# Cross-attention with layer norms, then a top-two mixture-of-experts layer

A Trainium2 kernel in raw Bass, and a series of changes to it. Each change is traced through the code, then its result is given.

The kernel first runs masked cross-attention over B batches of four 128-row tiles, with a layer norm before it and another after it, and stores the normalised rows to `xn_dram` and the bias-added residual to `out`. It then routes each token to two experts, gathers slot tiles of rows, multiplies them through `w_in` and `w_out` in four chunks, and scatter-adds the gated results into `out`. Most matmul operands (not those of `logits`) are split into a high and a low part, and three passes on `pe` sum their products in PSUM. `sp` loads raw data, `act`, `dve` and `pool` split, normalise and evacuate it, and `pool` also issues the gathers and scatter-adds. The engines are ordered only by semaphores that count finished steps, by one each or by 16 for a DMA, some of them seeded at the start so that the first waits pass.

## The inputs

The reference program's inputs, by name, type and shape:

~~~text
x: float32 [4, 512, 512]
ctx_2048: float32 [4, 512, 512]
mask_BxS2_bk0: bool [4, 512]
L0_ffn_router_weight: float32 [8, 512]
L0_ffn_w_in: float32 [8, 2048, 512]
L0_ffn_w_out: float32 [8, 512, 1024]
L0_ffn_bias: float32 [512]
~~~

## The kernel

This version passes the check below. Parts that the changes do not touch are left out, as marked.

~~~python
from contextlib import ExitStack
import concourse.bass as bass
from concourse import mybir
P = 128
F32 = mybir.dt.float32
F32R = mybir.dt.float32r
F16 = mybir.dt.float16
I32 = mybir.dt.int32
ALU = mybir.AluOpType
ACT = mybir.ActivationFunctionType
AX = mybir.AxisListType.X
TOP_K = 2
HI, LO = 0, 1
PASSES = ((HI, HI), (HI, LO), (LO, HI))
CHUNKS = 4
LN_EPS = 1e-5
NEG = -1e30
LOWEST = -3.0e38
def xattn_moe_kernel(nc, x, ctx_rows, ctx_cols, mask, router_cols, w_in, w_out, bias, out):
    T, D = x.shape
    B, M, _ = ctx_rows.shape
    E = router_cols.shape[1]
    KD = D // P
    KM = M // P
    TT = T // P
    TB = TT // B
    WI = w_in.shape[3]
    WO = w_out.shape[3]
    CF = WI // KD
    CG = CF // 2
    KS = CG // P
    SLOT_TILES = (TOP_K * T - E) // P + E
    ST1 = SLOT_TILES + 1
    SCALE = float(D) ** -0.5
    assert T % P == 0 and D == 512 and M == 512 and KS == 2 and TB == 4 and WO == KS * D
    xn_dram = nc.dram_tensor("xn_rows", (T, D), F32, kind="Internal").ap()
    with ExitStack() as ctx:
        def sb(name, shape, dt=F32):
            return ctx.enter_context(nc.sbuf_tensor(name, shape, dt))
        def sem(name):
            return ctx.enter_context(nc.semaphore(name))
        def sems(name, n):
            return [sem(f"{name}{i}") for i in range(n)]
        resid = sb("resid", [P, TT, D])
        win = sb("win", [P, 2, CHUNKS, WI], F32R)
# ... lines 46 to 49 left out
        rowsT = [sb(f"rowsT{i}", [P, 2, KD, P], F32R) for i in range(2)]
        work = sb("work", [P, 2, D])
        probs = sb("probs", [P, 2, D])
        gT = [sb(f"gT{i}", [P, 2, KS, P], F32R) for i in range(2)]
# ... lines 54 to 85 left out
        CTXW = 2 * 2 * KD * M
        def ctx_part(par, kind, part, k):
            off = kind * 2 * KD * M + part * KD * M + k * M
            return win_flat[:, bass.ds(par * CTXW + off, M)]
        probsT = [wout_flat[:, i * 2 * M:(i + 1) * 2 * M].rearrange("p (h k q) -> p h k q", h=2, k=KM)
                  for i in range(2)]
        MASK_AT = 4 * M
        mask_neg = wout_flat[:, MASK_AT:MASK_AT + 2 * M]
        ones_r = wout_flat[:, MASK_AT + 2 * M:MASK_AT + 2 * M + P]
        silus = [work[:, 0, i * CG:(i + 1) * CG] for i in range(2)]
        gated = [work[:, 1, i * CG:(i + 1) * CG] for i in range(2)]
        hot = resid[:].rearrange("p t d -> p (t d)")
        CT = TOP_K * TT
        lane_hot = hot[:, 0:CT * P].rearrange("p (q l) -> p q l", l=P)
        tile_hot = hot[:, CT * P:CT * (P + 3 * ST1)].rearrange("p (q i l) -> p q i l", i=3, l=ST1)
        tables = work[:].rearrange("p h d -> p (h d)").rearrange("p (i e t) -> p i e t", e=E, t=TT)
        (logits_et, both_et, before_et, upto_et, top1_et, top2_et, eq_et, _) = (tables[:, i, :, :] for i in range(8))
        small = rows[:, 1, 0:P]
        small_plan = rows[:, 1, P:P + E * ST1]
        plan_f = probs[0:1, 1, 0:7 * ST1].rearrange("p (i t) -> p i t", i=7)
        ctx_raw = [raw_in[:, 2, :].rearrange("p (k m) -> p k m", k=KD),
                   raw_in[:, 3, :].rearrange("p (k m) -> p k m", k=KD)]
        rows2 = raw_out[:, 0, :].rearrange("p (j d) -> p j d", j=2)
        rows2T = raw_out[:, 1, :].rearrange("p (j k q) -> p j k q", j=2, k=KD)
        mask_i = raw_out[:, 2, 0:M].bitcast(I32)
        bias_bc = raw_out[:, 3, M:2 * M]
        bank = [ctx.enter_context(nc.psum_tensor(f"bank{i}", [P, 512], F32)) for i in range(8)]
        b_rowsT = bank[0:2]
        b_scores = bank[2:4]
        b_probsT, b_rows2T, b_read, b_logits = bank[4:8]
        b_h = bank[0:4]
        b_gT = bank[4:6]
        b_xT, b_y = bank[6:8]
        x_in, x_rest, ctxT_in, ctxR_in, mask_in, router_in, bias_in = (sem(n) for n in (
            "x_in", "x_rest", "ctxT_in", "ctxR_in", "mask_in", "router_in", "bias_in"))
        consts = sem("consts")
        stats, rs_in, rs_sqrt, rs_step, rstd_ready = (sem(n) for n in ("stats", "rs_in", "rs_sqrt", "rs_step", "rstd_ready"))
        rows_ready, rowsT_done, rowsT_hi, rowsT_lo = (sem(n) for n in ("rows_ready", "rowsT_done", "rowsT_hi", "rowsT_lo"))
        ctx_hi, ctx_ready = sems("ctx_hi", 2), sems("ctx_ready", 2)
        mask_done = sem("mask_done")
        scores_done, maxed, negmax, exp_done = (sem(n) for n in ("scores_done", "maxed", "negmax", "exp_done"))
        probsT_done, probsT_hi, probsT_lo, read_done = (sem(n) for n in ("probsT_done", "probsT_hi", "probsT_lo", "read_done"))
        norm_step, resid_done, mv2_done = sem("norm_step"), sem("resid_done"), sem("mv2_done")
        xn_stored = sems("xn_stored", 2)
        rows2_ready, rows2T_done, rows2T_copied, logits_done, biased, out_based = (
            sem(n) for n in ("rows2_ready", "rows2T_done", "rows2T_copied", "logits_done", "biased", "out_based"))
        route, gate_exp, chosen, counts_done, onehots, token_sum, tokens_ready, plan_ready = (
            sem(n) for n in ("route", "gate_exp", "chosen", "counts_done", "onehots", "token_sum", "tokens_ready", "plan_ready"))
        raw_sem = sems("raw", CHUNKS)
        win_hi, win_ready, wout_hi, wout_ready = (sems(n, CHUNKS) for n in ("win_hi", "win_ready", "wout_hi", "wout_ready"))
        idx_ready, gathered, xT_done, xT_hi, xT_ready = (sem(n) for n in ("idx_ready", "gathered", "xT_done", "xT_hi", "xT_ready"))
        h_ready, silu_done, g_done, gT_done, gT_hi, gT_ready = (
            sem(n) for n in ("h_ready", "silu_done", "g_done", "gT_done", "gT_hi", "gT_ready"))
        y_part, y_copied, idx_to_ready, y_added = sem("y_part"), sem("y_copied"), sem("idx_to_ready"), sem("y_added")
        order = sem("order")
        x_tiles = x.rearrange("(n p) d -> p n d", p=P)
        out_tiles = out[0:T, :].rearrange("(n p) d -> p n d", p=P)
        xn_tiles = xn_dram.rearrange("(n p) d -> p n d", p=P)
        def at(tensor, i):
            return tensor[:, bass.ds(i, 1), :].rearrange("p o d -> p (o d)")
        def col(tensor, i):
            return tensor[:, bass.ds(i, 1)]
        block = ctx.enter_context(nc.Block())
        def ctx_pieces(b, j, last=False):
            pieces = []
            if not last:
                pieces.append((0, b + 1, j))
            if j < TB // 2:
                pieces.append((1, b, j + KM // 2))
            elif not last:
                pieces.append((1, b + 1, j - TB // 2))
            return pieces
        @block.sync
        def _(sp):
            def load_ctx(kind, b):
                src = (ctx_cols, ctx_rows)[kind]
                sp.dma_start(ctx_raw[kind], src[bass.ds(b, 1), :, :].rearrange("o (k p) m -> p (o k) m", p=P)).then_inc(
                    (ctxT_in, ctxR_in)[kind], 16)
            def load_mask(b):
                sp.dma_start(mask_i, mask[bass.ds(b, 1), :].to_broadcast((P, M))).then_inc(mask_in, 16)
            def load_win(c, e, **kw):
                sp.dma_start(raw_in[:, c, :], w_in[bass.ds(e, 1), c, :, :].rearrange("o p w -> (o p) w"), **kw).then_inc(raw_sem[c], 16)
            def load_wout(c, e, **kw):
                sp.dma_start(raw_out[:, c, :], w_out[bass.ds(e, 1), c, :, :].rearrange("o p w -> (o p) w"), **kw).then_inc(raw_sem[c], 16)
            def store_batch(b):
                for j in range(TB):
                    n = TB * b + j
                    sp.wait_ge(rows2_ready, n + 1)
                    sp.sem_inc(order, 1)
                    sp.dma_start(at(xn_tiles, n), rows2[:, j % 2, :]).then_inc(xn_stored[j % 2], 16)
                sp.wait_ge(biased, TB * b + TB)
                sp.sem_inc(order, 1)
                sp.dma_start(out_tiles[:, bass.ds(TB * b, TB), :], resid[:, bass.ds(TB * b, TB), :]).then_inc(out_based, 16)
            for p in range(2):
                sp.sem_inc(xn_stored[p], 16)
            sp.dma_start(resid[:, 0:TB, :], x_tiles[:, 0:TB, :]).then_inc(x_in, 16)
            load_ctx(0, 0)
            load_mask(0)
            load_ctx(1, 0)
            sp.dma_start(resid[:, TB:TT, :], x_tiles[:, TB:TT, :]).then_inc(x_rest, 16)
            sp.dma_start(router[:], router_cols.rearrange("(k p) e -> p k e", p=P)).then_inc(router_in, 16)
            sp.dma_start(bias_bc, bias.to_broadcast((P, D))).then_inc(bias_in, 16)
            for c in (0, 1):
                load_win(c, 0)
            def batch(b, first=False, last=False):
                if not last:
                    sp.wait_ge(ctx_ready[0], KD * b + KD)
                    sp.sem_inc(order, 1)
                    load_ctx(0, b + 1)
                    sp.wait_ge(mask_done, 2 * b + 2)
                    sp.sem_inc(order, 1)
                    load_mask(b + 1)
                    sp.wait_ge(ctx_ready[1], KM * b + KM)
                    sp.sem_inc(order, 1)
                    load_ctx(1, b + 1)
                if not first:
                    store_batch(b - 1)
            batch(0, first=True)
            with sp.Fori(1, B - 1) as b:
                batch(b)
# ... lines 206 to 215 left out
            sp.wait_ge(mask_done, 2 * B)
            for c in range(CHUNKS):
                sp.wait_ge(raw_sem[c], 16)
                load_wout(c, 0)
            sp.wait_ge(plan_ready, 1)
            first = sp.snap(sp.value_load(plan[0:1, 0, 0:1], min_val=0, max_val=E - 1))
            for c in range(CHUNKS):
                sp.wait_ge(win_ready[c], 1)
                sp.wait_ge(wout_ready[c], 1)
                sp.sem_inc(order, 1)
                load_win(c, first, cond=(first != 0))
                load_wout(c, first, cond=(first != 0))
            with sp.Fori(0, SLOT_TILES) as t:
                live = sp.snap(sp.value_load(plan[0:1, 3, bass.ds(t, 1)], min_val=0, max_val=1))
                with sp.If(live != 0):
                    wanted = sp.snap(sp.value_load(plan[0:1, 2, bass.ds(t, 1)], min_val=0, max_val=1))
                    e = sp.snap(sp.value_load(nxt[0:1, bass.ds(t, 1)], min_val=0, max_val=E - 1))
                    split = sp.snap(t + 2)
                    for c in range(CHUNKS):
                        sp.wait_ge(wout_ready[c], split)
                        sp.sem_inc(order, 1)
                        sp.wait_ge(h_ready, 4 * t + c + 1)
                        sp.sem_inc(order, 1)
                        load_win(c, e, cond=(wanted != 0))
                        load_wout(c, e, cond=(wanted != 0))
            used = sp.snap(sp.value_load(in_use[0:1, 0:1], min_val=1, max_val=SLOT_TILES))
            loads = sp.snap(32 * used + 64)
            sp.wait_ge(y_added, 16 * used + 16)
            sp.sem_inc(order, 1)
            for c in range(CHUNKS):
                sp.wait_ge(raw_sem[c], loads)
                sp.sem_inc(order, 1)
        @block.gpsimd
        def _(pool):
            pool.memset(ones[:], 1.0).then_inc(consts, 1)
            pool.memset(work[:, 0, :], 0.0).then_inc(consts, 1)
            pool.memset(mask_neg.bitcast(F32), 0.0).then_inc(consts, 1)
            pool.memset(ones_r.bitcast(F32), 1.0).then_inc(consts, 1)
            pool.memset(not_first[:], 1.0).then_inc(consts, 1)
            pool.wait_ge(consts, 5)
            pool.dma_start(out[T:T + P, :], work[:, 0, :]).then_inc(y_added, 16)
            pool.affine_select(ident[:], ones[:], pattern=[[-1, P]], compare_op=ALU.is_equal, fill=0.0,
                               base=0, channel_multiplier=1).then_inc(consts, 1)
            pool.affine_select(earlier[:], ones[:], pattern=[[1, P]], compare_op=ALU.is_gt, fill=0.0,
                               base=0, channel_multiplier=-1).then_inc(consts, 1)
            pool.memset(not_first[:, :, 0:1], 0.0).then_inc(consts, 1)
            for dst, pattern, base, per_partition in (
                    (lane_ids, [[1, P]], 0, 0), (falling, [[-1, E]], E, 0), (tile_starts, [[P, TT]], 0, 0),
                    (token_ids, [[P, TT]], 1, 1), (spare_row, [[0, 1]], T + 1, 1)):
                pool.iota(dst[:], pattern=pattern, base=base, channel_multiplier=per_partition,
                          allow_small_or_imprecise_dtypes=True).then_inc(consts, 1)
            def ctx_lo(kind, b, k):
                pool.wait_ge(ctx_hi[kind], KD * b + k + 1)
                pool.sem_inc(order, 1)
                pool.tensor_tensor(ctx_part(b % 2, kind, LO, k), ctx_raw[kind][:, k, :],
                                   ctx_part(b % 2, kind, HI, k), ALU.subtract).then_inc(ctx_ready[kind], 1)
            def add_bias(b, j):
                n = TB * b + j
                pool.wait_ge(rows2_ready, n + 1)
                pool.sem_inc(order, 1)
                pool.tensor_tensor(at(resid, n), at(resid, n), bias_bc, ALU.add).then_inc(biased, 1)
            def batch(b, first=False, last=False):
                for j in range(TB):
                    for piece in ctx_pieces(b, j, last):
                        ctx_lo(*piece)
                if not first:
                    for j in range(TB):
                        add_bias(b - 1, j)
            for k in range(KD):
                ctx_lo(0, 0, k)
            for k in range(KM // 2):
                ctx_lo(1, 0, k)
            pool.wait_ge(bias_in, 16)
            batch(0, first=True)
            with pool.Fori(1, B - 1) as b:
# ... lines 291 to 294 left out
            def lo_of(kind, c):
                dst, raw = ((win, raw_in), (wout, raw_out))[kind]
                return pool.tensor_tensor(dst[:, LO, c, :], raw[:, c, :], dst[:, HI, c, :], ALU.subtract)
            def wout_lo(c, r, flag):
                with pool.If(flag != 0):
                    pool.wait_ge(wout_hi[c], r + 1)
                    lo_of(1, c).then_inc(wout_ready[c], 1)
                with pool.Else():
                    pool.wait_ge(wout_hi[c], r + 1)
                    pool.wait_ge(wout_ready[c], r)
                    pool.sem_inc(order, 1)
                    pool.tensor_copy(sink_pool[:, c:c + 1], ones[:, 0:1]).then_inc(wout_ready[c], 1)
            def gather(t):
                pool.wait_ge(idx_ready, t + 1)
                pool.sem_inc(order, 1)
                pool.indirect_dma_start(rows[:, 0, :], None, xn_dram,
                                        bass.IndirectOffsetOnAxis(idx[:], 0)).then_inc(gathered, 16)
            for c in range(CHUNKS):
                pool.wait_ge(win_hi[c], 1)
                lo_of(0, c).then_inc(win_ready[c], 1)
            for c in range(CHUNKS):
                pool.wait_ge(wout_hi[c], 1)
                lo_of(1, c).then_inc(wout_ready[c], 1)
            for p in range(2):
                pool.wait_ge(xn_stored[p], 16 * (TT // 2) + 16)
            pool.wait_ge(out_based, 16 * B)
            pool.wait_ge(y_added, 16)
            pool.wait_ge(tokens_ready, 1)
            pool.tensor_copy(idx[:], token_of[:, 0:1]).then_inc(idx_ready, 1)
            gather(0)
            pool.wait_ge(plan_ready, 1)
            changed = pool.snap(pool.value_load(plan[0:1, 1, 0:1], min_val=0, max_val=1))
            for c in range(CHUNKS - 1):
                wout_lo(c, 1, changed)
            def tile(t):
                this_changed = pool.snap(pool.value_load(plan[0:1, 1, bass.ds(t, 1)], min_val=0, max_val=1))
                next_changed = pool.snap(pool.value_load(plan[0:1, 1, bass.ds(t + 1, 1)], min_val=0, max_val=1))
                pool.wait_ge(gathered, 16 * t + 16)
                pool.tensor_copy(idx[:], col(token_of, t + 1)).then_inc(idx_ready, 1)
                pool.wait_ge(xT_done, t + 1)
                gather(t + 1)
                wout_lo(CHUNKS - 1, t + 1, this_changed)
                for c in range(CHUNKS - 1):
                    wout_lo(c, t + 2, next_changed)
                pool.wait_ge(y_added, 16 * t + 16)
                pool.tensor_copy(idx_to[:], col(target_of, t)).then_inc(idx_to_ready, 1)
                pool.wait_ge(idx_to_ready, t + 1)
                pool.wait_ge(y_copied, t + 2)
                pool.sem_inc(order, 1)
                pool.indirect_dma_start(out, bass.IndirectOffsetOnAxis(idx_to[:], 0), probs[:, 0, :], None,
                                        compute_op=ALU.add).then_inc(y_added, 16)
            with pool.Fori(0, SLOT_TILES) as t:
                live = pool.snap(pool.value_load(plan[0:1, 3, bass.ds(t, 1)], min_val=0, max_val=1))
                with pool.If(live != 0):
                    tile(t)
            used = pool.snap(pool.value_load(in_use[0:1, 0:1], min_val=1, max_val=SLOT_TILES))
            pool.wait_ge(gathered, 16 * used + 16)
        @block.tensor
        def _(pe):
            pe.sem_inc(rowsT_done, 2)
            pe.sem_inc(scores_done, 2)
            pe.sem_inc(probsT_done, 2)
# ... lines 357 to 360 left out
            pe.sem_inc(y_part, 2)
            pe.wait_ge(consts, 7)
            def transposes(dst, src, n):
                for k in range(n):
                    mm = pe.transpose(dst[:, k * P:(k + 1) * P], src[:, k * P:(k + 1) * P], ident[:])
                return mm
            def rows_turn(n, j):
                pe.wait_ge(rows_ready, n + 1)
                pe.wait_ge(rowsT_lo, n + 1)
                transposes(b_rowsT[j % 2], rows[:, j % 2, :], KD).then_inc(rowsT_done, 1)
# ... lines 371 to 384 left out
            def probs_turn(n, j):
                pe.wait_ge(exp_done, n + 3)
                pe.wait_ge(probsT_lo, n + 1)
                transposes(b_probsT, probs[:, j % 2, :], KM).then_inc(probsT_done, 1)
            def read(n, b, j):
                par = b % 2
                pe.wait_ge(ctx_ready[1], KM * b + KM)
                pe.wait_ge(probsT_lo, n + 2)
                pe.wait_ge(resid_done, n + 2)
                m = 0
                for k in range(KM):
                    for s, v in PASSES:
                        mm = pe.matmul(b_read[:], probsT[j % 2][:, s, k, :], ctx_part(par, 1, v, k),
                                       start=(m == 0), stop=(m == 3 * KM - 1))
                        m += 1
                mm.then_inc(read_done, 1)
            def rows2_turn(b, j):
                n = TB * b + j
                pe.wait_ge(rows2_ready, n + 1)
                pe.wait_ge(rows2T_copied, n + 1)
                transposes(b_rows2T, rows2[:, j % 2, :], KD).then_inc(rows2T_done, 1)
            def logits(b, j):
                n = TB * b + j
                pe.wait_ge(rows2T_copied, n + 2)
                for k in range(KD):
                    mm = pe.matmul(b_logits[:, bass.ds(n * E, E)], rows2T[:, j % 2, k, :], router[:, k, :],
                                   start=(k == 0), stop=(k == KD - 1))
                mm.then_inc(logits_done, 1)
            def slot(b, j, first=False, last=False):
# ... lines 414 to 429 left out
                if not first and j == 3:
                    logits(b - 1, 2)
                    rows2_turn(b - 1, 3)
                    logits(b - 1, 3)
            pe.wait_ge(router_in, 16)
            rows_turn(0, 0)
            for j in range(TB):
# ... lines 437 to 457 left out
            def x_turn(t):
                pe.wait_ge(gathered, 16 * t + 16)
                pe.wait_ge(xT_ready, t + 1)
                transposes(b_xT, rows[:, 0, :], KD).then_inc(xT_done, 1)
            def up(t, c):
                if c == 0:
                    pe.wait_ge(xT_ready, t + 2)
                pe.wait_ge(win_ready[c], t + 2)
                pe.wait_ge(g_done, 4 * t + c + 1)
                m = 0
                for k in range(KD):
                    for s, v in PASSES:
                        mm = pe.matmul(b_h[c][:], rowsT[0][:, s, k, :], win[:, v, c, k * CF:(k + 1) * CF],
                                       start=(m == 0), stop=(m == 3 * KD - 1))
                        m += 1
                mm.then_inc(h_ready, 1)
            def g_turn(t, c):
                pe.wait_ge(g_done, 4 * t + c + 5)
                pe.wait_ge(gT_ready, 4 * t + c + 1)
                transposes(b_gT[c % 2], gated[c % 2], KS).then_inc(gT_done, 1)
            def down(t, c):
                pe.wait_ge(gT_ready, 4 * t + c + 3)
                pe.wait_ge(wout_ready[c], t + 2)
                if c == 0:
                    pe.wait_ge(y_copied, t + 1)
                m = 0
                for k in range(KS):
                    for s, v in PASSES:
                        mm = pe.matmul(b_y[:], gT[c % 2][:, s, k, :], wout[:, v, c, k * D:(k + 1) * D],
                                       start=(c == 0 and m == 0), stop=(c == CHUNKS - 1 and m == 3 * KS - 1))
                        m += 1
                mm.then_inc(y_part, 1)
            def tile(t):
                up(t, 1)
                g_turn(t, 0)
                up(t, 2)
                g_turn(t, 1)
                down(t, 0)
                up(t, 3)
                g_turn(t, 2)
                down(t, 1)
                x_turn(t + 1)
                down(t, 2)
                g_turn(t, 3)
                up(t + 1, 0)
                down(t, 3)
# ... lines 504 to 506 left out
            with pe.Fori(0, SLOT_TILES) as t:
                live = pe.snap(pe.value_load(plan[0:1, 3, bass.ds(t, 1)], min_val=0, max_val=1))
                with pe.If(live != 0):
                    tile(t)
        @block.scalar
        def _(act):
            act.sem_inc(exp_done, 2)
            act.sem_inc(rows2T_copied, 1)
            def root(r, cols):
                act.wait_ge(rs_in, r + 1)
                act.activation(ve[:, 1, cols], ve[:, 0, cols], ACT.Sqrt).then_inc(rs_sqrt, 1)
            def ctx_hi_of(kind, b, k):
                act.wait_ge((ctxT_in, ctxR_in)[kind], 16 * b + 16)
                act.activation(ctx_part(b % 2, kind, HI, k), ctx_raw[kind][:, k, :], ACT.Copy).then_inc(ctx_hi[kind], 1)
            def split_ctx(b, j, first, last):
                for kind, of, k in ctx_pieces(b, j, last):
                    if kind == 0:
                        act.wait_ge(scores_done, TB * b + 2)
                    elif j >= 2:
                        act.wait_ge(read_done, TB * b + 2)
                    elif not first:
                        act.wait_ge(read_done, TB * b - TB + 2)
                    ctx_hi_of(kind, of, k)
            def rows_hi(n, j):
                act.wait_ge(rowsT_done, n + 3)
                act.wait_ge(scores_done, n + 1)
                act.activation(rowsT[j % 2][:, HI, :, :].rearrange("p k q -> p (k q)"), b_rowsT[j % 2][:], ACT.Copy).then_inc(rowsT_hi, 1)
            def exps(n, j):
                act.wait_ge(negmax, n + 1)
                act.wait_ge(probsT_done, n + 1)
                act.activation(probs[:, j % 2, :], b_scores[j % 2][:], ACT.Exp, bias=smax[:, j, 1:2], scale=SCALE,
                               accum_out=smax[:, j, 2:3]).then_inc(exp_done, 1)
            def probs_hi(n, j):
                act.wait_ge(probsT_done, n + 3)
                act.wait_ge(read_done, n + 1)
                act.activation(probsT[j % 2][:, HI, :, :].rearrange("p k q -> p (k q)"), b_probsT[:], ACT.Copy).then_inc(probsT_hi, 1)
            def normalise2(b, j):
                n = TB * b + j
                act.wait_ge(rstd_ready, 2 * b + 6)
                act.wait_ge(rows2T_done, n + 1)
                act.wait_ge(xn_stored[j % 2], 32 * b + 16 * (j // 2) + 16)
                act.activation(rows2[:, j % 2, :], at(resid, n), ACT.Identity, bias=shift2[:, j:j + 1],
                               scale=rstd[:, j:j + 1]).then_inc(rows2_ready, 1)
            def rows2_copy(b, j):
                n = TB * b + j
                act.wait_ge(rows2T_done, n + 3)
                act.wait_ge(logits_done, n + 1)
                act.activation(rows2T[:, j % 2, :, :].rearrange("p k q -> p (k q)"), b_rows2T[:], ACT.Copy).then_inc(rows2T_copied, 1)
            def slot(b, j, first=False, last=False):
                n = TB * b + j
                if not (last and j == TB - 1):
                    rows_hi(n + 1, j + 1)
                if j == 2:
                    root(b + 1, slice(TB, 2 * TB) if first else slice(0, TB) if last else slice(0, 2 * TB))
                if not first and j == 2:
                    normalise2(b - 1, 0)
# ... lines 563 to 599 left out
            def hi_of(kind, c):
                dst, raw = ((win, raw_in), (wout, raw_out))[kind]
                return act.activation(dst[:, HI, c, :], raw[:, c, :], ACT.Copy)
            def split(kind, c, r, flag, used=None):
                done = (win_hi, wout_hi)[kind][c]
                with act.If(flag != 0):
                    if used is not None:
                        act.wait_ge(*used)
                    act.wait_ge(raw_sem[c], 32 * r + 32)
                    hi_of(kind, c).then_inc(done, 1)
                with act.Else():
                    act.wait_ge(done, r)
                    act.copy(sink_act[:, kind * CHUNKS + c:kind * CHUNKS + c + 1], ones[:, 0:1]).then_inc(done, 1)
            def win_split(c, t, flag):
                split(0, c, t + 1, flag, (h_ready, 4 * t + c - 3))
            def wout_split(c, t, flag):
                split(1, c, t + 1, flag, (y_part, 4 * t + c - 1))
            def x_hi(t):
                act.wait_ge(xT_done, t + 1)
                act.activation(rowsT[0][:, HI, :, :].rearrange("p k q -> p (k q)"), b_xT[:], ACT.Copy).then_inc(xT_hi, 1)
            def silu(t, c):
                act.wait_ge(h_ready, 4 * t + c + 1)
                act.wait_ge(g_done, 4 * t + c + 3)
                act.activation(silus[c % 2], b_h[c][:, 0:CG], ACT.Silu).then_inc(silu_done, 1)
            def g_hi(t, c):
                act.wait_ge(gT_done, 4 * t + c + 3)
                act.wait_ge(y_part, 4 * t + c + 1)
                act.activation(gT[c % 2][:, HI, :, :].rearrange("p k q -> p (k q)"), b_gT[c % 2][:, 0:CG], ACT.Copy).then_inc(gT_hi, 1)
            def tile(t):
                silu(t, 1)
                g_hi(t, 0)
                next_changed = act.snap(act.value_load(plan[0:1, 1, bass.ds(t + 1, 1)], min_val=0, max_val=1))
                win_split(0, t + 1, next_changed)
                silu(t, 2)
                g_hi(t, 1)
                win_split(1, t + 1, next_changed)
                this_changed = act.snap(act.value_load(plan[0:1, 1, bass.ds(t, 1)], min_val=0, max_val=1))
                wout_split(CHUNKS - 1, t, this_changed)
                silu(t, 3)
                g_hi(t, 2)
                win_split(2, t + 1, next_changed)
                act.wait_ge(h_ready, 4 * t + 4)
                x_hi(t + 1)
                wout_split(0, t + 1, next_changed)
                g_hi(t, 3)
                silu(t + 1, 0)
                win_split(3, t + 1, next_changed)
                wout_split(1, t + 1, next_changed)
                wout_split(2, t + 1, next_changed)
# ... lines 649 to 654 left out
            act.wait_ge(plan_ready, 1)
            changed = act.snap(act.value_load(plan[0:1, 1, 0:1], min_val=0, max_val=1))
            split(0, 0, 1, changed)
            x_hi(0)
            for c in (1, 2, 3):
                split(0, c, 1, changed)
            silu(0, 0)
            for c in range(CHUNKS - 1):
                split(1, c, 1, changed)
            with act.Fori(0, SLOT_TILES) as t:
                live = act.snap(act.value_load(plan[0:1, 3, bass.ds(t, 1)], min_val=0, max_val=1))
                with act.If(live != 0):
                    tile(t)
        @block.vector
        def _(dve):
            dve.sem_inc(rowsT_lo, 2)
            dve.sem_inc(probsT_lo, 1)
            dve.sem_inc(resid_done, 2)
            dve.sem_inc(g_done, 4)
            dve.sem_inc(gT_ready, 2)
            dve.sem_inc(xT_ready, 1)
            dve.sem_inc(y_copied, 1)
            FIRST, SECOND, BOTH = slice(TB, 2 * TB), slice(0, TB), slice(0, 2 * TB)
            def stats1(b, js):
                for j in js:
                    n = TB * b + j
                    dve.bn_stats(bn1[:, j, :], at(resid, n)).then_inc(stats, 1)
                dve.wait_ge(stats, 2 * TB * b + 2 * js[0] + 2)
                if not (isinstance(b, int) and b == 0):
                    dve.wait_ge(rows_ready, TB * b - TB + js[-1] + 1)
                dve.sem_inc(order, 1)
                for j in js:
                    dve.bn_aggr(mvs[:, TB + j, :], bn1[:, j, :]).then_inc(stats, 1)
            def root_in(r, cols):
                dve.tensor_scalar(ve[:, 0, cols], mvs[:, cols, 1], LN_EPS, None, ALU.add).then_inc(rs_in, 1)
            def root_out(r, cols, second):
                n = cols
                dve.wait_ge(rs_sqrt, r + 1)
                dve.reciprocal(ve[:, 2, n], ve[:, 1, n]).then_inc(rs_step, 1)
                dve.wait_ge(rs_step, 4 * r + 1)
# ... lines 695 to 699 left out
                dve.wait_ge(rs_step, 4 * r + 4)
                dve.tensor_tensor(rstd[:, n], ve[:, 2, n], ve[:, 3, n], ALU.mult).then_inc(rstd_ready, 1)
                dve.wait_ge(rstd_ready, 2 * r + 1)
                if second:
                    dve.scalar_tensor_tensor(out=shift2[:], in0=mvs[:, 0:TB, 0], scalar=-1.0, in1=rstd[:, 0:TB],
                                             op0=ALU.mult, op1=ALU.mult).then_inc(rstd_ready, 1)
                    dve.wait_ge(rstd_ready, 2 * r + 2)
                else:
                    dve.sem_inc(rstd_ready, 1)
            def normalise(n, j):
                dve.wait_ge(rowsT_done, n + 1)
                dve.tensor_scalar(rows[:, j % 2, :], at(resid, n), mvs[:, TB + j, 0:1],
                                  rstd[:, TB + j:TB + j + 1], ALU.subtract, ALU.mult).then_inc(rows_ready, 1)
            def rows_lo(n, j):
                dve.wait_ge(rowsT_hi, n + 1)
                hl = rowsT[j % 2]
                dve.tensor_tensor(hl[:, LO, :, :].rearrange("p k q -> p (k q)"), b_rowsT[j % 2][:],
                                  hl[:, HI, :, :].rearrange("p k q -> p (k q)"), ALU.subtract).then_inc(rowsT_lo, 1)
            def mask_row(b):
                dve.wait_ge(mask_in, 16 * b + 16)
                dve.tensor_scalar(mask_neg[0:1, bass.ds((b % 2) * M, M)], mask_i[0:1, :], -1.0, -NEG / SCALE,
                                  ALU.add, ALU.mult).then_inc(mask_done, 1)
                dve.tensor_reduce(valid[:, bass.ds(b, 1)], mask_i, AX, ALU.max).then_inc(mask_done, 1)
            def row_max(n, j):
                dve.wait_ge(scores_done, n + 3)
                dve.tensor_reduce(smax[:, j, 0:1], b_scores[j % 2][:], AX, ALU.max).then_inc(maxed, 1)
                dve.wait_ge(maxed, n + 1)
                dve.tensor_scalar(smax[:, j, 1:2], smax[:, j, 0:1], -SCALE, None, ALU.mult).then_inc(negmax, 1)
            def probs_lo(n, j):
                dve.wait_ge(probsT_hi, n + 1)
                dve.tensor_tensor(probsT[j % 2][:, LO, :, :].rearrange("p k q -> p (k q)"), b_probsT[:],
                                  probsT[j % 2][:, HI, :, :].rearrange("p k q -> p (k q)"), ALU.subtract).then_inc(probsT_lo, 1)
            def residual(n, b, j):
# ... lines 733 to 740 left out
                dve.wait_ge(resid_done, n + 3)
                dve.sem_inc(order, 1)
                dve.bn_stats(bn2[:, j, :], at(resid, n)).then_inc(norm_step, 1)
                dve.wait_ge(norm_step, 3 * n + 3)
                dve.sem_inc(order, 1)
                dve.bn_aggr(mvs[:, j, :], bn2[:, j, :]).then_inc(mv2_done, 1)
            def slot(b, j, first=False, last=False):
# ... lines 748 to 759 left out
                if not last and j < 2:
                    if j == 0:
                        dve.wait_ge(x_rest, 16)
                        dve.sem_inc(order, 1)
                    stats1(b + 1, (2 * j, 2 * j + 1))
                if j == 1:
# ... lines 766 to 770 left out
                if j == 3 and not last:
                    mask_row(b + 1)
            dve.wait_ge(consts, 3)
            dve.wait_ge(x_in, 16)
            stats1(0, (0, 1))
            stats1(0, (2, 3))
# ... lines 777 to 796 left out
            steps = [0]
            def step(ins):
                ins.then_inc(route, 1)
                steps[0] += 1
                dve.wait_ge(route, steps[0])
            def by_expert(table):
                return table.rearrange("p e t -> p t e")
            def per_tile(a):
                return a.unsqueeze(1).to_broadcast((P, E, TT))
            def per_expert(a):
                return a.unsqueeze(2).to_broadcast((P, E, TT))
            def flat(a):
                return a.rearrange("p e t -> p (e t)")
            max1, max2, first1, first2, gate_sum = (small[:, i * TT:(i + 1) * TT] for i in range(5))
            n_tiles, ends, starts = (small[:, 5 * TT + i * E:5 * TT + (i + 1) * E] for i in range(3))
            dve.wait_ge(logits_done, TT + 2)
            dve.wait_ge(consts, 13)
            dve.wait_ge(y_added, 16)
            step(dve.tensor_copy(by_expert(logits_et), b_logits[:, 0:TT * E].rearrange("p (t e) -> p t e", e=E)))
            def pick(top, first, most):
                step(dve.tensor_reduce(most, by_expert(logits_et), AX, ALU.max))
                step(dve.tensor_tensor(eq_et, logits_et, per_tile(most), ALU.is_equal))
                step(dve.tensor_tensor(eq_et, eq_et, per_expert(falling[:]), ALU.mult))
                step(dve.tensor_reduce(first, by_expert(eq_et), AX, ALU.max))
                step(dve.tensor_tensor(top, per_expert(falling[:]), per_tile(first), ALU.is_equal))
            pick(top1_et, first1, max1)
            step(dve.tensor_scalar(eq_et, top1_et, 2.0, -1.0, ALU.mult, ALU.add))
            step(dve.scalar_tensor_tensor(out=logits_et, in0=eq_et, scalar=LOWEST, in1=logits_et, op0=ALU.mult, op1=ALU.min))
            pick(top2_et, first2, max2)
            step(dve.tensor_tensor(both_et, top1_et, top2_et, ALU.add))
            step(dve.tensor_tensor_scan(flat(upto_et), flat(not_first[:]), flat(both_et), 0.0, ALU.mult, ALU.add))
            dve.tensor_tensor(before_et, upto_et, both_et, ALU.subtract).then_inc(chosen, 1)
            dve.tensor_tensor(gate_in[:], max2, max1, ALU.subtract).then_inc(gate_exp, 1)
            dve.wait_ge(gate_exp, 2)
            step(dve.tensor_scalar(gate_sum, gate_out[:], 1.0, None, ALU.add))
# ... lines 832 to 850 left out
            def per_choice(a, n):
                return a.rearrange("p c t -> p (c t)").unsqueeze(2).to_broadcast((P, CT, n))
# ... lines 853 to 886 left out
            def win_lo(c, r, flag):
                with dve.If(flag != 0):
                    dve.wait_ge(win_hi[c], r + 1)
                    dve.tensor_tensor(win[:, LO, c, :], raw_in[:, c, :], win[:, HI, c, :], ALU.subtract).then_inc(win_ready[c], 1)
                with dve.Else():
                    dve.wait_ge(win_hi[c], r + 1)
                    dve.wait_ge(win_ready[c], r)
                    dve.tensor_copy(sink_dve[:, c:c + 1], ones[:, 0:1]).then_inc(win_ready[c], 1)
            def x_lo(t):
                dve.wait_ge(xT_hi, t + 1)
                dve.tensor_tensor(rowsT[0][:, LO, :, :].rearrange("p k q -> p (k q)"), b_xT[:],
                                  rowsT[0][:, HI, :, :].rearrange("p k q -> p (k q)"), ALU.subtract).then_inc(xT_ready, 1)
            def product(t, c):
                dve.wait_ge(silu_done, 4 * t + c + 1)
                dve.wait_ge(gT_done, 4 * t + c + 1)
                dve.tensor_tensor(gated[c % 2], b_h[c][:, CG:CF], silus[c % 2], ALU.mult).then_inc(g_done, 1)
            def g_lo(t, c):
                dve.wait_ge(gT_hi, 4 * t + c + 1)
                dve.tensor_tensor(gT[c % 2][:, LO, :, :].rearrange("p k q -> p (k q)"), b_gT[c % 2][:, 0:CG],
                                  gT[c % 2][:, HI, :, :].rearrange("p k q -> p (k q)"), ALU.subtract).then_inc(gT_ready, 1)
            def y_out(t):
                dve.wait_ge(y_part, 4 * t + CHUNKS + 2)
                dve.wait_ge(y_added, 16 * t + 16)
                dve.sem_inc(order, 1)
                dve.tensor_scalar(probs[:, 0, :], b_y[:], col(gate_of, t), None, ALU.mult).then_inc(y_copied, 1)
            def tile(t):
                next_changed = dve.snap(dve.value_load(plan[0:1, 1, bass.ds(t + 1, 1)], min_val=0, max_val=1))
                for c in (1, 2, 3):
                    product(t, c)
                    g_lo(t, c - 1)
                    win_lo(c - 1, t + 2, next_changed)
                x_lo(t + 1)
                g_lo(t, 3)
                product(t + 1, 0)
                y_out(t)
                win_lo(3, t + 2, next_changed)
            dve.wait_ge(plan_ready, 1)
            changed = dve.snap(dve.value_load(plan[0:1, 1, 0:1], min_val=0, max_val=1))
            win_lo(0, 1, changed)
            x_lo(0)
# ... lines 927 to 929 left out
            with dve.Fori(0, SLOT_TILES) as t:
                live = dve.snap(dve.value_load(plan[0:1, 3, bass.ds(t, 1)], min_val=0, max_val=1))
                with dve.If(live != 0):
                    tile(t)
def kernel(x, ctx_2048, mask_BxS2_bk0, L0_ffn_router_weight, L0_ffn_w_in, L0_ffn_w_out, L0_ffn_bias):
# ... lines 935 to 937 left out
    B, S, D = x.shape
    E, H = L0_ffn_w_out.shape[0], L0_ffn_w_out.shape[2]
    CG = H // CHUNKS
# ... lines 941 to 954 left out
    aps = [nc.dram_tensor(name, a.shape, mybir.dt.from_np(a.dtype), kind="ExternalInput").ap()
           for name, a in arrays.items()]
    out = nc.dram_tensor("out", (B * S + P, D), F32, kind="ExternalOutput").ap()
# ... lines 958 to 961 left out
~~~

## The check

Each version is built for the chip and then run in the instruction-level simulator with its race detector on. The run must end, and the outputs must be finite and agree with the reference within bounds. A version can fail by a data race (a PSUM bank conflict among them), a semaphore race, a deadlock, NaN or inf, wrong values, a read of memory that it has not written, or a refusal by the build. The simulator fills memory that was never written with NaN and refuses most reads of bytes that still belong to an earlier tile.

## Change 1, to the kernel above

~~~diff
--- before.py
+++ after.py
@@ -542,7 +542,7 @@
                 act.activation(probsT[j % 2][:, HI, :, :].rearrange("p k q -> p (k q)"), b_probsT[:], ACT.Copy).then_inc(probsT_hi, 1)
             def normalise2(b, j):
                 n = TB * b + j
-                act.wait_ge(rstd_ready, 2 * b + 6)
+                act.wait_ge(rstd_ready, 2 * b + 5)
                 act.wait_ge(rows2T_done, n + 1)
                 act.wait_ge(xn_stored[j % 2], 32 * b + 16 * (j // 2) + 16)
                 act.activation(rows2[:, j % 2, :], at(resid, n), ACT.Identity, bias=shift2[:, j:j + 1],
~~~

The change lowers the count of `rstd_ready` that `normalise2` waits for from `2 * b + 6` to `2 * b + 5`. Two things are to be checked: whether the `rstd` values that `normalise2` reads are those of its own batch at that count, and whether `root_out`'s write of `shift2` is ordered before `normalise2` reads it as its bias.

`slot` on `act` calls `root` with `b + 1` and, from the second batch on, `normalise2(b - 1, 0)` after it, so the second norm of batch b belongs to `root_out` with r = b + 2. Each `root_out` adds two to `rstd_ready`, which stands at 2r when it begins. The `tensor_tensor` that writes `rstd[:, n]` makes it 2(b + 2) + 1 = 2b + 5. The `rstd` values read at that count are therefore the ones just written for batch b.

The sixth count comes from the `scalar_tensor_tensor` with `out=shift2[:]`. `dve` starts that write after `dve.wait_ge(rstd_ready, 2 * r + 1)`, which is also 2b + 5. One count thus releases both the write of `shift2` on `dve` and the read `bias=shift2[:, j:j + 1]` on `act`.

The other two waits of `normalise2` count transposes on `pe` and stores on `sp`, and the write of `shift2` raises neither. For b = 0 both engines go at count 5 and nothing orders them: `act` can read a bias that is not yet written. This is a data race on `shift2`.

Verdict: it fails with a data race.

Result: the version failed with a data race.

~~~text
RaceCondition: Single-core race (core 0)
READ(shift2) without proper synchronization with prior op WRITE(shift2) which is DVE instruction #100, but this READ is only synchronized with DVE instructions through #99.
Prior Instruction I-3232 : DVE TensorScalarPtr wait:S[rstd_ready]>=R[DVE_tmp_3229] out=[dt.float32@shift2_set:[[4, 128], [1, 4]]] in=[dt.float32@mvs_set:[[16, 128], [2, 4]], -1, dt.float32@rstd_set:[[8, 128], [1, 4]]] op0=AluOpType.mult reverse0=False op1=AluOpType.mult reverse1=False apply_transpose=False is_tensor_scalar_addr=False is_scalar_tensor_tensor=True is_tensor_tensor_scan=False negate_second_output=False  update:S[rstd_ready]++1
[cut]
~~~

## Change 2, to the kernel above

This one passes the check and is taken as given; a later change starts from it.

~~~diff
--- before.py
+++ after.py
@@ -116,8 +116,8 @@
         b_h = bank[0:4]
         b_gT = bank[4:6]
         b_xT, b_y = bank[6:8]
-        x_in, x_rest, ctxT_in, ctxR_in, mask_in, router_in, bias_in = (sem(n) for n in (
-            "x_in", "x_rest", "ctxT_in", "ctxR_in", "mask_in", "router_in", "bias_in"))
+        x_in, x_rest, ctxT_in, ctxR_in, mask_in, router_in, bias_in, spare_zero = (sem(n) for n in (
+            "x_in", "x_rest", "ctxT_in", "ctxR_in", "mask_in", "router_in", "bias_in", "spare_zero"))
         consts = sem("consts")
         stats, rs_in, rs_sqrt, rs_step, rstd_ready = (sem(n) for n in ("stats", "rs_in", "rs_sqrt", "rs_step", "rstd_ready"))
         rows_ready, rowsT_done, rowsT_hi, rowsT_lo = (sem(n) for n in ("rows_ready", "rowsT_done", "rowsT_hi", "rowsT_lo"))
@@ -240,7 +240,7 @@
                         load_wout(c, e, cond=(wanted != 0))
             used = sp.snap(sp.value_load(in_use[0:1, 0:1], min_val=1, max_val=SLOT_TILES))
             loads = sp.snap(32 * used + 64)
-            sp.wait_ge(y_added, 16 * used + 16)
+            sp.wait_ge(y_added, 16 * used)
             sp.sem_inc(order, 1)
             for c in range(CHUNKS):
                 sp.wait_ge(raw_sem[c], loads)
@@ -336,7 +336,7 @@
                 wout_lo(CHUNKS - 1, t + 1, this_changed)
                 for c in range(CHUNKS - 1):
                     wout_lo(c, t + 2, next_changed)
-                pool.wait_ge(y_added, 16 * t + 16)
+                pool.wait_ge(y_added, 16 * t)
                 pool.tensor_copy(idx_to[:], col(target_of, t)).then_inc(idx_to_ready, 1)
                 pool.wait_ge(idx_to_ready, t + 1)
                 pool.wait_ge(y_copied, t + 2)
@@ -906,7 +906,7 @@
                                   gT[c % 2][:, HI, :, :].rearrange("p k q -> p (k q)"), ALU.subtract).then_inc(gT_ready, 1)
             def y_out(t):
                 dve.wait_ge(y_part, 4 * t + CHUNKS + 2)
-                dve.wait_ge(y_added, 16 * t + 16)
+                dve.wait_ge(y_added, 16 * t)
                 dve.sem_inc(order, 1)
                 dve.tensor_scalar(probs[:, 0, :], b_y[:], col(gate_of, t), None, ALU.mult).then_inc(y_copied, 1)
             def tile(t):
~~~

## Change 3, on top of change 2

~~~diff
--- before.py
+++ after.py
@@ -185,6 +185,8 @@
             sp.dma_start(resid[:, TB:TT, :], x_tiles[:, TB:TT, :]).then_inc(x_rest, 16)
             sp.dma_start(router[:], router_cols.rearrange("(k p) e -> p k e", p=P)).then_inc(router_in, 16)
             sp.dma_start(bias_bc, bias.to_broadcast((P, D))).then_inc(bias_in, 16)
+            sp.wait_ge(consts, 2)
+            sp.dma_start(out[T:T + P, :], work[:, 0, :]).then_inc(spare_zero, 16)
             for c in (0, 1):
                 load_win(c, 0)
             def batch(b, first=False, last=False):
@@ -230,10 +232,9 @@
                 with sp.If(live != 0):
                     wanted = sp.snap(sp.value_load(plan[0:1, 2, bass.ds(t, 1)], min_val=0, max_val=1))
                     e = sp.snap(sp.value_load(nxt[0:1, bass.ds(t, 1)], min_val=0, max_val=E - 1))
-                    split = sp.snap(t + 2)
                     for c in range(CHUNKS):
-                        sp.wait_ge(wout_ready[c], split)
-                        sp.sem_inc(order, 1)
+                        sp.wait_ge(wout_ready[c], t + 2)
+                        sp.wait_ge(win_ready[c], t + 2)
                         sp.wait_ge(h_ready, 4 * t + c + 1)
                         sp.sem_inc(order, 1)
                         load_win(c, e, cond=(wanted != 0))
@@ -253,7 +254,6 @@
             pool.memset(ones_r.bitcast(F32), 1.0).then_inc(consts, 1)
             pool.memset(not_first[:], 1.0).then_inc(consts, 1)
             pool.wait_ge(consts, 5)
-            pool.dma_start(out[T:T + P, :], work[:, 0, :]).then_inc(y_added, 16)
             pool.affine_select(ident[:], ones[:], pattern=[[-1, P]], compare_op=ALU.is_equal, fill=0.0,
                                base=0, channel_multiplier=1).then_inc(consts, 1)
             pool.affine_select(earlier[:], ones[:], pattern=[[1, P]], compare_op=ALU.is_gt, fill=0.0,
@@ -318,7 +318,7 @@
             for p in range(2):
                 pool.wait_ge(xn_stored[p], 16 * (TT // 2) + 16)
             pool.wait_ge(out_based, 16 * B)
-            pool.wait_ge(y_added, 16)
+            pool.wait_ge(spare_zero, 16)
             pool.wait_ge(tokens_ready, 1)
             pool.tensor_copy(idx[:], token_of[:, 0:1]).then_inc(idx_ready, 1)
             gather(0)
@@ -811,7 +811,7 @@
             n_tiles, ends, starts = (small[:, 5 * TT + i * E:5 * TT + (i + 1) * E] for i in range(3))
             dve.wait_ge(logits_done, TT + 2)
             dve.wait_ge(consts, 13)
-            dve.wait_ge(y_added, 16)
+            dve.wait_ge(spare_zero, 16)
             step(dve.tensor_copy(by_expert(logits_et), b_logits[:, 0:TT * E].rearrange("p (t e) -> p t e", e=E)))
             def pick(top, first, most):
                 step(dve.tensor_reduce(most, by_expert(logits_et), AX, ALU.max))
~~~

The change moves the zeroing store of `out`'s spare rows from `pool` to `sp`, counted on `spare_zero` instead of `y_added`, and adds a `win_ready` wait to `sp`'s reload loop. Two things are to be checked: whether `work[:, 0, :]` is zeroed once `consts` reaches 2, and whether each `y_added` wait covers every earlier scatter-add with the count starting from zero.

`pool` issues `pool.memset(ones[:], 1.0)` and then `pool.memset(work[:, 0, :], 0.0)`, each adding one to `consts`. Every GpSimd core finishes its share of one instruction before starting the next, and an instruction completes when all eight cores have, so completions keep program order. At count 2 `work[:, 0, :]` is zero. These memsets wait for nothing, so `sp` is not held up. `spare_zero` at 16 means that the store has landed; `pool` waits for that before `gather(0)` and `dve` before writing `logits_et` into `work`.

`y_added` now starts at 0 and gains 16 per scatter-add. `pool.wait_ge(y_added, 16 * t)` needs tiles 0 to t - 1 complete, and scatter-add t is issued after it, so two never fill one count. `y_out(t)` waits for the same 16t before writing `probs[:, 0, :]`. `sp` ends on `16 * used`, 16 for each tile in use.

The added `win_ready` wait blocks nothing new: `up(t, c)` waits for `win_ready[c]` at t + 2 before its matmuls raise `h_ready` to 4t + c + 1, which `sp` awaits anyway.

Verdict: it passes the check.

Result: the version passed the check.

## Change 4, on top of change 3

~~~diff
--- before.py
+++ after.py
@@ -232,16 +232,18 @@
                 with sp.If(live != 0):
                     wanted = sp.snap(sp.value_load(plan[0:1, 2, bass.ds(t, 1)], min_val=0, max_val=1))
                     e = sp.snap(sp.value_load(nxt[0:1, bass.ds(t, 1)], min_val=0, max_val=E - 1))
+                    split = sp.snap(t + 2)
                     for c in range(CHUNKS):
-                        sp.wait_ge(wout_ready[c], t + 2)
-                        sp.wait_ge(win_ready[c], t + 2)
-                        sp.wait_ge(h_ready, 4 * t + c + 1)
+                        h = sp.snap(4 * t + c + 1)
+                        sp.wait_ge(wout_ready[c], split)
+                        sp.wait_ge(win_ready[c], split)
+                        sp.wait_ge(h_ready, h)
                         sp.sem_inc(order, 1)
                         load_win(c, e, cond=(wanted != 0))
                         load_wout(c, e, cond=(wanted != 0))
             used = sp.snap(sp.value_load(in_use[0:1, 0:1], min_val=1, max_val=SLOT_TILES))
             loads = sp.snap(32 * used + 64)
-            sp.wait_ge(y_added, 16 * used)
+            sp.wait_ge(y_added, 16 * used + 16)
             sp.sem_inc(order, 1)
             for c in range(CHUNKS):
                 sp.wait_ge(raw_sem[c], loads)
@@ -336,7 +338,7 @@
                 wout_lo(CHUNKS - 1, t + 1, this_changed)
                 for c in range(CHUNKS - 1):
                     wout_lo(c, t + 2, next_changed)
-                pool.wait_ge(y_added, 16 * t)
+                pool.wait_ge(y_added, 16 * t + 16)
                 pool.tensor_copy(idx_to[:], col(target_of, t)).then_inc(idx_to_ready, 1)
                 pool.wait_ge(idx_to_ready, t + 1)
                 pool.wait_ge(y_copied, t + 2)
@@ -542,7 +544,7 @@
                 act.activation(probsT[j % 2][:, HI, :, :].rearrange("p k q -> p (k q)"), b_probsT[:], ACT.Copy).then_inc(probsT_hi, 1)
             def normalise2(b, j):
                 n = TB * b + j
-                act.wait_ge(rstd_ready, 2 * b + 6)
+                act.wait_ge(rstd_ready, 2 * b + 5)
                 act.wait_ge(rows2T_done, n + 1)
                 act.wait_ge(xn_stored[j % 2], 32 * b + 16 * (j // 2) + 16)
                 act.activation(rows2[:, j % 2, :], at(resid, n), ACT.Identity, bias=shift2[:, j:j + 1],
@@ -674,6 +676,7 @@
             dve.sem_inc(gT_ready, 2)
             dve.sem_inc(xT_ready, 1)
             dve.sem_inc(y_copied, 1)
+            dve.sem_inc(y_added, 16)
             FIRST, SECOND, BOTH = slice(TB, 2 * TB), slice(0, TB), slice(0, 2 * TB)
             def stats1(b, js):
                 for j in js:
@@ -906,7 +909,7 @@
                                   gT[c % 2][:, HI, :, :].rearrange("p k q -> p (k q)"), ALU.subtract).then_inc(gT_ready, 1)
             def y_out(t):
                 dve.wait_ge(y_part, 4 * t + CHUNKS + 2)
-                dve.wait_ge(y_added, 16 * t)
+                dve.wait_ge(y_added, 16 * t + 16)
                 dve.sem_inc(order, 1)
                 dve.tensor_scalar(probs[:, 0, :], b_y[:], col(gate_of, t), None, ALU.mult).then_inc(y_copied, 1)
             def tile(t):
~~~

The change snaps the wait values in `sp`'s reload loop, seeds `y_added` with 16 from `dve` while raising its three waits by 16, and lowers `normalise2`'s wait on `rstd_ready` by one. Two things are to be checked: whether the seeded `y_added` still counts every earlier scatter-add at each wait, and whether `shift2` is written before `normalise2` reads it.

`dve.sem_inc(y_added, 16)` stands among the increments that open `dve`'s program, and each scatter-add adds 16. By the sums alone, the seed and t scatter-adds make 16t + 16, the value that `pool` and `y_out(t)` now wait for, and `16 * used + 16` is the same sum over all tiles in use; the sums do not show that a semaphore raised by `pool`'s DMAs may be seeded. `pool` issues scatter-add t only after its own wait, so a later one cannot fill the count. The snapped `split` and `h` keep the values t + 2 and 4t + c + 1.

`rstd_ready` gains two per `root_out`. In `slot`, `act` runs `root` for `b + 1` before `normalise2(b - 1, 0)`, so `normalise2` of batch b uses r = b + 2. The `rstd` write lifts the count to 2r + 1 = 2b + 5 and the `shift2` write to 2b + 6.

`normalise2` now goes at 2b + 5, the very count at which `dve` passes `dve.wait_ge(rstd_ready, 2 * r + 1)` and begins writing `shift2[:]`. `act` can read `bias=shift2[:, j:j + 1]` while that write is unfinished, and its waits on `rows2T_done` and `xn_stored` do not count the write. The two accesses to `shift2` race.

Verdict: it fails with a data race.

Result: the version failed with a data race.

~~~text
RaceCondition: Single-core race (core 0)
READ(shift2) without proper synchronization with prior op WRITE(shift2) which is DVE instruction #100, but this READ is only synchronized with DVE instructions through #99.
Prior Instruction I-3234 : DVE TensorScalarPtr wait:S[rstd_ready]>=R[DVE_tmp_3231] out=[dt.float32@shift2_set:[[4, 128], [1, 4]]] in=[dt.float32@mvs_set:[[16, 128], [2, 4]], -1, dt.float32@rstd_set:[[8, 128], [1, 4]]] op0=AluOpType.mult reverse0=False op1=AluOpType.mult reverse1=False apply_transpose=False is_tensor_scalar_addr=False is_scalar_tensor_tensor=True is_tensor_tensor_scan=False negate_second_output=False  update:S[rstd_ready]++1
[cut]
~~~

## Change 5, to the kernel above

~~~diff
--- before.py
+++ after.py
@@ -230,10 +230,9 @@
                 with sp.If(live != 0):
                     wanted = sp.snap(sp.value_load(plan[0:1, 2, bass.ds(t, 1)], min_val=0, max_val=1))
                     e = sp.snap(sp.value_load(nxt[0:1, bass.ds(t, 1)], min_val=0, max_val=E - 1))
-                    split = sp.snap(t + 2)
                     for c in range(CHUNKS):
-                        sp.wait_ge(wout_ready[c], split)
-                        sp.sem_inc(order, 1)
+                        sp.wait_ge(wout_ready[c], t + 2)
+                        sp.wait_ge(win_ready[c], t + 2)
                         sp.wait_ge(h_ready, 4 * t + c + 1)
                         sp.sem_inc(order, 1)
                         load_win(c, e, cond=(wanted != 0))
~~~

The change has `sp`'s reload loop also wait for `win_ready[c]` before reloading a chunk, writes `t + 2` in place of `split`, and drops one `sem_inc` on `order`. Two things are to be checked: whether every read of `raw_in` and `raw_out` for chunk `c` precedes its reload, and whether `win_ready[c]` can reach `t + 2` without depending on that reload.

`raw_in[:, c, :]` is read by `hi_of` on `act` and then by `win_lo` on `dve` (in round 0 by `lo_of` on `pool`), which waits for `win_hi[c]` first. `raw_out[:, c, :]` is read by `hi_of` and then by `wout_lo` on `pool`, which waits for `wout_hi[c]`. Round r lifts `win_ready[c]` and `wout_ready[c]` to r + 1: round 0 makes them 1, and round t + 1 makes them t + 2. `sp` now waits for t + 2 on both before `load_win` and `load_wout`, so both readers of both buffers have finished with rounds up to t + 1 before tile t's reload overwrites them.

Round t + 1 waits for `raw_sem[c]` at 32(t + 1) + 32 = 32t + 64. The two load rounds before the loop supply 64 and tiles 0 to t - 1 supply 32 each, so tile t's reload is not needed for `win_ready[c]` to reach t + 2.

The wait also adds no edge: `up(t, c)` waits for `win_ready[c]` at t + 2 before its last matmul lifts `h_ready` to 4t + c + 1, and `sp` waits for that value too. No circle arises.

Verdict: it passes the check.

Result: the version passed the check.
